# Second graph convolution: output stores and residual loads moved from the sync queue to the scalar queue, with a new schedule for the adjacency reloads

A Trainium2 kernel in raw Bass, reviewed for correctness before it was run.

## The reference

~~~python
import numpy as np
import jax
import jax.numpy as jnp
def _softmax(x, axis=-1):
    return jax.nn.softmax(x, axis=axis)
def _gelu(x):
    return jax.nn.gelu(x, approximate=True)
def _silu(x):
    return jax.nn.silu(x)
def _sigmoid(x):
    return jax.nn.sigmoid(x)
def _layernorm(x, axis=-1, eps=1e-5):
    m = jnp.mean(x, axis=axis, keepdims=True)
    v = jnp.var(x, axis=axis, keepdims=True)
    return (x - m) / jnp.sqrt(v + eps)
def _scatter_add(tgt, idx, src, axis=0):
    return tgt.at[idx].add(src)
def _segment_sum(src, seg, n):
    return jax.ops.segment_sum(src, seg, n)
kernel_name = 'mk_adj_resnorm_d2_adj_512_d5411a'
def setup_inputs(seed: int = 0):
    np.random.seed(seed)
    _w = jnp.asarray
    def _rec_inputs():
        import jax
        import jax.numpy as jnp
        _gk = jax.random.key(seed)
        x = -0.0002928 + 1 * jax.random.normal(jax.random.fold_in(_gk, 1), (4096, 512), jnp.float32)
        _a = jax.random.bernoulli(jax.random.fold_in(_gk, 2), 0.00390625, (4096, 4096))
        _a = jnp.logical_or(_a, jnp.swapaxes(_a, -1, -2))
        _a = jnp.logical_or(_a, jnp.eye(4096, dtype=bool))
        _af = _a.astype(jnp.float32)
        _af = _af * jax.random.uniform(jax.random.fold_in(_gk, 3), (4096, 4096), jnp.float32, 0.05, 5.41998)
        adj = _af
        return x, adj
    x, adj = _rec_inputs()
    def _L0_gnn_setup():
        import jax, jax.numpy as jnp
        import numpy as np
        N = 8192
        D = 512
        key = jax.random.key(seed)
        ks = jax.random.split(key, 6)
        s = 1.0 / np.sqrt(D)
        return {'x': jax.random.normal(ks[0], (N, D), jnp.float32), 'spatial_encoding': jax.random.normal(ks[1], (N, N), jnp.float32), 'edge_encoding': jax.random.normal(ks[2], (N, N), jnp.float32), 'Wq': jax.random.normal(ks[3], (D, D), jnp.float32) * s, 'bq': jnp.zeros((D,), jnp.float32), 'Wk': jax.random.normal(ks[4], (D, D), jnp.float32) * s, 'bk': jnp.zeros((D,), jnp.float32), 'Wv': jax.random.normal(ks[5], (D, D), jnp.float32) * s, 'bv': jnp.zeros((D,), jnp.float32)}
    _L0_gnn_all = _L0_gnn_setup()
    _L0_gnn_in = {k: v for k, v in _L0_gnn_all.items() if k in ('Wq', 'bq', 'Wk', 'bk', 'Wv', 'bv', )}
    del _L0_gnn_all
    def _L1_gnn_setup():
        import jax, jax.numpy as jnp
        import numpy as np
        N, NFEAT, NHID = (10000, 512, 128)
        key = jax.random.key(seed)
        k_x, k_adj, k_w1, k_b1, k_w2, k_b2 = jax.random.split(key, 6)
        x = jax.random.normal(k_x, (N, NFEAT), dtype=jnp.float32)
        adj = jax.random.uniform(k_adj, (N, N), dtype=jnp.float32)
        s1 = 1.0 / np.sqrt(NHID)
        s2 = 1.0 / np.sqrt(NFEAT)
        W1 = jax.random.uniform(k_w1, (NFEAT, NHID), minval=-s1, maxval=s1, dtype=jnp.float32)
        b1 = jax.random.uniform(k_b1, (NHID,), minval=-s1, maxval=s1, dtype=jnp.float32)
        W2 = jax.random.uniform(k_w2, (NHID, NFEAT), minval=-s2, maxval=s2, dtype=jnp.float32)
        b2 = jax.random.uniform(k_b2, (NFEAT,), minval=-s2, maxval=s2, dtype=jnp.float32)
        return {'x': x, 'adj': adj, 'W1': W1, 'b1': b1, 'W2': W2, 'b2': b2}
    _L1_gnn_all = _L1_gnn_setup()
    _L1_gnn_in = {k: v for k, v in _L1_gnn_all.items() if k in ('W1', 'b1', 'W2', 'b2', )}
    del _L1_gnn_all
    return {
        "x": x,
        "adj": adj,
        "L0_gnn_Wq": _L0_gnn_in["Wq"],
        "L0_gnn_bq": _L0_gnn_in["bq"],
        "L0_gnn_Wk": _L0_gnn_in["Wk"],
        "L0_gnn_bk": _L0_gnn_in["bk"],
        "L0_gnn_Wv": _L0_gnn_in["Wv"],
        "L0_gnn_bv": _L0_gnn_in["bv"],
        "L1_gnn_W1": _L1_gnn_in["W1"],
        "L1_gnn_b1": _L1_gnn_in["b1"],
        "L1_gnn_W2": _L1_gnn_in["W2"],
        "L1_gnn_b2": _L1_gnn_in["b2"],
    }
def reference(x, adj, L0_gnn_Wq, L0_gnn_bq, L0_gnn_Wk, L0_gnn_bk, L0_gnn_Wv, L0_gnn_bv, L1_gnn_W1, L1_gnn_b1, L1_gnn_W2, L1_gnn_b2):
    import jax
    import jax.numpy as jnp
    def _L0_gnn_ref(x, spatial_encoding, edge_encoding, Wq, bq, Wk, bk, Wv, bv):
        import jax, jax.numpy as jnp
        import numpy as np
        N = 8192
        D = 512
        q = x @ Wq.T + bq
        k = x @ Wk.T + bk
        v = x @ Wv.T + bv
        scale = 1.0 / jnp.sqrt(jnp.asarray(q.shape[-1], q.dtype))
        a = q @ k.T * scale + spatial_encoding + edge_encoding
        attn = jax.nn.softmax(a, axis=-1)
        return attn @ v
    def _L1_gnn_ref(x, adj, W1, b1, W2, b2):
        import jax, jax.numpy as jnp
        import numpy as np
        N, NFEAT, NHID = (10000, 512, 128)
        h = jax.nn.relu(adj @ (x @ W1) + b1)
        out = adj @ (h @ W2) + b2
        return out
    x = _layernorm(x + _L0_gnn_ref(x, adj, adj, L0_gnn_Wq, L0_gnn_bq, L0_gnn_Wk, L0_gnn_bk, L0_gnn_Wv, L0_gnn_bv), axis=-1)
    x = _layernorm(x + _L1_gnn_ref(x, adj, L1_gnn_W1, L1_gnn_b1, L1_gnn_W2, L1_gnn_b2), axis=-1)
    return x
_drawn_inputs = setup_inputs
def setup_inputs(seed=0):
    import zlib
    import numpy as np
    out = dict(_drawn_inputs(seed))
    spreads = {'L0_gnn_bq': (0.0, 0.396), 'L0_gnn_bk': (0.0, 2.0), 'L0_gnn_bv': (0.0, 0.1)}
    factors = {'L1_gnn_b1': 23.096, 'L1_gnn_b2': 64.0}
    for name, (base, spread) in spreads.items():
        noise = np.random.default_rng([zlib.crc32(name.encode()), seed]).standard_normal(out[name].shape)
        drawn = base * np.exp(spread * noise) if base else spread * noise
        out[name] = jnp.asarray(drawn.astype(out[name].dtype))
    for name, factor in factors.items():
        out[name] = (out[name] * factor).astype(out[name].dtype)
    return out
~~~

## The kernel before

This version passed the check below.

Parts that the change does not touch are left out, as marked.

~~~python
import math
from contextlib import ExitStack
import concourse.bass as bass
from concourse import mybir
F32 = mybir.dt.float32
F16 = mybir.dt.float16
BF16 = mybir.dt.bfloat16
U32 = mybir.dt.uint32
ALU = mybir.AluOpType
ACT = mybir.ActivationFunctionType
AX = mybir.AxisListType.X
ALL_MAX = bass.bass_isa.ReduceOp.max
P = 128
N, D, F = 4096, 512, 128
KD = D // P
NT = N // P
BANK = 512
XG = 4
IW = 256
IT = IW // P
NI = N // IW
NB = N // IW
NS = NI * NB
RING = 20
LAG = NB + 2
EXP_LAG = LAG - 1
STAGE = 3
ADJ_RING = 2
U_BANKS = 2 * IT
EPS = 1e-5
TOP = 2.0 ** 13
TINY = 2.0 ** -40
EXP_BITS = 0x7F800000
LOGIT = 0.5 / math.sqrt(D)
P_UP = 2.0 ** 12
X1_UP = 2.0 ** 10
Y_DOWN = 2.0 ** -18
X1_RING = 8
Y_FIRST = NS + 1
CW = 2 * IW
NC = N // CW
UNITS = NC * NB
UNIT = 2 * IT * IW
RAW_RING = 6
SLOTS = 33
Z_RING = 2
H_BANKS = 3
O_RING = 4
TW = CW // P
ORDER = [list(range(NC)), list(range(NC))[::-1]]
EARLY = 14
Y_LAST = (5, 9)
LEAD = 4
OUT_AT = 1
O_AT = (4, 7, 10, 13)
STATS_DELAY, NORM_DELAY, STORE_DELAY = 1, 5, 7
def unit_plan():
    units, loads, slot_of = [], [], {}
    free = [(0, slot) for slot in range(SLOTS)]
    for conv in range(2):
        for k, ic in enumerate(ORDER[conv]):
            for b in range(NB):
                n = len(units)
                load = None
                if conv == 0 or (ic, b) not in slot_of:
                    after, slot_of[ic, b] = free.pop(0)
                    load = len(loads)
                    loads.append((ic, b, slot_of[ic, b], after))
                units.append((conv, k, ic, b, load))
                if conv or n < UNITS - SLOTS:
                    free.append((n + 1, slot_of.pop((ic, b))))
    split_at = [[] for _ in units]
    for first, end, start, stop in ((EARLY, UNITS, 0, UNITS - 1), (UNITS, len(loads), UNITS + 2, 2 * UNITS - LEAD)):
        for load in range(first, end):
            split_at[start + (load - first) * (stop - start) // (end - first)].append(load)
    own = {u[4]: n for n, u in enumerate(units)}
    for n, ls in enumerate(split_at):
        assert all(loads[l][3] <= n and own[l] >= n for l in ls)
    return units, loads, split_at
def output_plan(delay):
    at = [[] for _ in range(2 * UNITS + 1)]
    for n in range(NT):
        at[min(UNITS + NB * (n // TW + 1) + O_AT[n % TW] + delay, 2 * UNITS)].append(n)
    return at
def gnn_program(nc, x, adj, wq, bq, wk, bk, wv, bv, w1, b1, w2, b2, out, x1_dram, g_dram, at_dram):
    with ExitStack() as ctx:
        def sb(name, shape, dt):
            return ctx.enter_context(nc.sbuf_tensor(name, shape, dt))
        def sem(name):
            return ctx.enter_context(nc.semaphore(name))
        xT = sb("xT", [P, 2, KD * N], F16)
        xv = sb("xv", [P, NT, D], F32)
        ring = sb("ring", [P, RING, BANK], F32)
        gT = sb("gT", [P, 2, 2 * KD * IW], F16)
        adj_in = sb("adj_in", [P, ADJ_RING, IT, 2 * IW], F32)
        stage = sb("stage", [P, STAGE, BANK], F32)
        pT = sb("pT", [P, 2, 2, BANK], F16)
        xr = sb("xr", [P, IT, D], F32)
        run_max = sb("run_max", [P, BANK], F32)
        den = sb("den", [P, BANK], F32)
        fold = sb("fold", [P, IW], F32)
        max_row = sb("max_row", [P, IW], F32)
        ident = sb("ident", [P, P], F32)
        ones = sb("ones", [P, P], F32)
        adj_max = sb("adj_max", [P, NB], F32)
        adj_all = sb("adj_all", [P, NI], F32)
        c_all = sb("c_all", [P, NT], F32)
        bq_c = sb("bq_c", [P, KD], F32)
        bk_c = sb("bk_c", [P, KD], F32)
        gb_c = sb("gb_c", [P, KD], F32)
        b1_c = sb("b1_c", [P, 1], F32)
        x_max = sb("x_max", [P, NT // XG], F32)
        q_max = sb("q_max", [P, IT], F32)
        bn = sb("bn", [P, 6], F32)
        mv = sb("mv", [P, O_RING, 2], F32)
        veps = sb("veps", [P, O_RING], F32)
        rstd = sb("rstd", [P, O_RING], F32)
        h_max = sb("h_max", [P, NC], F32)
        shift = sb("shift", [P, O_RING], F32)
        minus_mean = sb("minus_mean", [P, O_RING], F32)
        names = ["m0", "m1", "m2", "m3", "st_m", "st_wv", "st_w1", "st_gb", "mx_m", "mx_wv", "mx_w1", "mx_gb",
                 "e_m", "e_wv", "e_w1", "s_m", "s_wv", "s_w1", "mx_bv", "st_x", "mx_x", "e_x", "s_x", "k_g", "k_v",
                 "bound", "e_v", "s_v", "e_g", "s_g", "k_gs", "k_u", "k_l", "c0", "t0", "t1", "st_a", "mx_a",
                 "e_a", "s_a", "inv_h", "e_h", "s_h", "inv_z", "minus_half", "minus_one"]
        sc = sb("sc", [P, len(names)], F32)
        col = {name: sc[:, i:i + 1] for i, name in enumerate(names)}
        def cols(first, last):
            return sc[:, names.index(first):names.index(last) + 1]
        def flat(ap):
            return ap.rearrange("p a b -> p (a b)")
        def xt_block(part, k, tile, width=P):
            return xT[:, part, k * N + tile * P:k * N + tile * P + width]
        xt_tiles = [xT[:, part, :].rearrange("p (k n) -> p k n", k=KD) for part in range(2)]
        v_hl = xv[:, :, :].bitcast(F16).rearrange("p t (two d) -> p t two d", two=2)
# ... lines 135 to 161 left out
        split = [a.rearrange("p (two n) -> p two n", two=2) for a in split]
        assert len(split) == SLOTS
        h_hl = y_hl
        ht_place = [hT[:, D * i:D * (i + 1)] for i in range(8)]
        z_f, o_row, w2_s, b2_row = ht_place[0:2], ht_place[2:6], ht_place[6], ht_place[7]
        x1_res = [rest[:, D * i:D * (i + 1)] for i in range(O_RING)]
        bank = [ctx.enter_context(nc.psum_tensor(f"bank{i}", [P, BANK], F32)) for i in range(8)]
        s_bank, a_bank, misc, u_bank = bank[0:2], bank[2], bank[3], bank[4:8]
# ... lines 170 to 174 left out
        o_bank = [bank[6], bank[7], bank[3]]
        d_small, d_wq, d_wk, d_wv, d_w1, d_late, d_x1 = (
            sem(s) for s in ("d_small", "d_wq", "d_wk", "d_wv", "d_w1", "d_late", "d_x1"))
        d_x = [sem(f"d_xgroup{i}") for i in range(NT // XG)]
        d_gout = [sem(f"d_gout{i}") for i in range(2)]
# ... lines 180 to 184 left out
        d_raw = [sem(f"d_raw{i}") for i in range(RAW_RING)]
        d_res = [sem(f"d_res{i}") for i in range(O_RING)]
        d_out = [sem(f"d_out{i}") for i in range(O_RING)]
        p_pre, p_xt, p_v, p_g, p_at, p_qk, p_mt, p_mr, p_pv, p_den, p_x1t, p_y, p_unit, p_ht, p_o = (
            sem("p_" + s) for s in "pre xt v g at qk mt mr pv den x1t y unit ht o".split())
        a_pre, a_xt, a_v, a_gf, a_g, a_at, a_exp, a_p, a_mr, a_w1, a_x1t, a_y, a_unit, a_h, a_ht, a_z, a_o = (
            sem("a_" + s) for s in "pre xt v gf g at exp p mr w1 x1t y unit h ht z o".split())
        v_st, v_sc, v_sx, v_pre, v_xt, v_c, v_vf, v_v, v_g, v_add, v_run, v_fold, v_diag, v_sub, v_p, v_abs = (
# ... lines 193 to 195 left out
        g_id, g_ar, g_den, g_rstd, g_res, g_norm, g_orstd = (sem("g_" + s) for s in "id ar den rstd res norm orstd".split())
        units, loads, split_at = unit_plan()
        block = ctx.enter_context(nc.Block())
        @block.sync
        def _(sp):
# ... lines 201 to 235 left out
            x_chunks = x.rearrange("(i t p) d -> i p t d", t=IT, p=P)
            x1_chunks = x1_dram.rearrange("(i t p) d -> i p t d", t=IT, p=P)
            sp.dma_start(xr[:, :, :], x_chunks[0]).then_inc(d_xr, 16)
            for g in range(2):
                sp.wait_ge(d_gout[g], 32 * (NT // XG // 2))
            def load_raw(l):
                ic, b = loads[l][:2]
                if l >= RAW_RING:
                    sp.wait_ge(a_unit, l - RAW_RING + 1)
                    sp.wait_ge(v_unit, l - RAW_RING + 1)
                sp.dma_start(raw[l % RAW_RING].rearrange("p (i c) -> p i c", i=2),
                             at_dram.rearrange("(c i b) p n -> c b p i n", i=2, b=NB)[ic, b]
                             ).then_inc(d_raw[l % RAW_RING], 16)
            def load_x1(t):
                if t >= X1_RING:
                    sp.wait_ge(p_x1t, t - X1_RING + 1)
                sp.dma_start(x1_in[t % X1_RING], x1_dram[P * t:P * (t + 1), :]).then_inc(d_x1in[t % X1_RING], 16)
            x1_loads = 0
            for s in range(NS + LAG + 4):
                if s < NS:
                    sp.wait_ge(a_at, s + 1)
                    sp.dma_start(at_dram[s], stage[:, s % STAGE, :]).then_inc(d_at[s % STAGE], 16)
                    if s % 2 and s // 2 + ADJ_RING < NS // 2:
                        sp.wait_ge(p_at, s + 1)
                        load_adj(s // 2 + ADJ_RING)
                    i, b = divmod(s, NB)
                    if b == 0 and 1 <= i < NI - 1:
                        sp.wait_ge(p_qk, s)
                        load_gt(i + 1)
                j, b = divmod(s, NB)
                if b == 5 and 2 <= j < NI + 1:
                    sp.wait_ge(v_x1, j - 1)
                    sp.dma_start(x1_chunks[j - 2], xr[:, :, :]).then_inc(d_x1, 16)
                if b == 7 and 2 <= j < NI + 1:
                    sp.wait_ge(d_x1, 16 * (j - 1))
                    sp.dma_start(xr[:, :, :], x_chunks[j - 1]).then_inc(d_xr, 16)
                if s == NS:
                    sp.wait_ge(p_qk, NS)
                    sp.dma_start(w1_raw, w1.rearrange("(k p) f -> p k f", p=P)).then_inc(d_w1, 16)
                    for t in range(X1_RING):
                        load_x1(t)
                    x1_loads = X1_RING
                    for i in range(STAGE):
                        sp.wait_ge(d_at[i], 16 * len(range(i, NS, STAGE)))
                    for l in range(RAW_RING):
                        load_raw(l)
                if NS + LAG - EARLY <= s < NS + LAG:
                    load_raw(RAW_RING + s - (NS + LAG - EARLY))
                if s > Y_FIRST:
                    for _ in range(2):
                        if x1_loads < NT - 2 and (x1_loads < NT - 4 or s >= NS + 7):
                            load_x1(x1_loads)
                            x1_loads += 1
            sp.wait_ge(v_x1, NI)
            sp.dma_start(x1_chunks[NI - 1], xr[:, :, :]).then_inc(d_x1, 16)
            def rows_of(n):
                t = TW * ORDER[1][n // TW] + n % TW
                return slice(P * t, P * (t + 1))
            def load_residual(n):
                sp.dma_start(x1_res[n % O_RING], x1_dram[rows_of(n), :]).then_inc(d_res[n % O_RING], 16)
            def store_output(n):
                sp.wait_ge(a_o, n + 1)
                sp.dma_start(out[rows_of(n), :], o_row[n % O_RING]).then_inc(d_out[n % O_RING], 16)
                if n + O_RING < NT:
                    load_residual(n + O_RING)
            stores = output_plan(STORE_DELAY)
            for n, (conv, k, ic, b, _) in enumerate(units):
                for load in split_at[n]:
                    if load == UNITS + NC:
                        sp.wait_ge(p_ht, NC)
                        sp.dma_start(w2_s, w2[:, :]).then_inc(d_late, 16)
                        sp.dma_start(b2_row, b2.rearrange("(o d) -> o d", o=1).broadcast_to([P, D])).then_inc(d_late, 16)
                    if load + RAW_RING < len(loads):
                        load_raw(load + RAW_RING)
                if n == UNITS:
                    sp.wait_ge(d_x1, 16 * NI)
                    sp.wait_ge(p_y, NT // 2)
                    for tile in range(O_RING):
                        load_residual(tile)
                for tile in stores[n]:
                    store_output(tile)
            for tile in stores[-1]:
                store_output(tile)
            for i in range(O_RING):
                sp.wait_ge(d_out[i], 16 * (NT // O_RING))
        @block.tensor
        def _(pe):
            def product(dst, pairs):
                for i, (ah, al, bh, bl) in enumerate(pairs):
                    pe.matmul(dst, ah, bh, start=(i == 0), stop=False)
                    pe.matmul(dst, ah, bl, start=False, stop=False)
                    last = pe.matmul(dst, al, bh, start=False, stop=(i == len(pairs) - 1))
                return last
            def accumulate(dst, pairs):
                for i, (a, b) in enumerate(pairs):
                    last = pe.matmul(dst, a, b, start=(i == 0), stop=(i == len(pairs) - 1))
                return last
            pe.wait_ge(d_wq, 16)
            pe.wait_ge(d_wk, 16)
            for k in range(KD):
                accumulate(m_bank[k][:, :], [(wq_raw[:, e, P * k:P * (k + 1)], wk_raw[:, e, :]) for e in range(KD)]
                           ).then_inc(p_pre, 1)
            pe.wait_ge(d_small, 16 * 5)
            for k in range(KD):
                last = accumulate(bank[2][:, k:k + 1], [(wk_raw[:, e, P * k:P * (k + 1)], bq_c[:, e:e + 1]) for e in range(KD)])
            last.then_inc(p_pre, 1)
            everywhere = [P, P]
            accumulate(bank[3][:, :], [(bk_c[:, e:e + 1].broadcast_to(everywhere), wq_raw[:, e, :]) for e in range(KD)]
                       ).then_inc(p_pre, 1)
            accumulate(bank[6][:, 0:1], [(bq_c[:, e:e + 1].broadcast_to(everywhere), bk_c[:, e:e + 1]) for e in range(KD)]
                       ).then_inc(p_pre, 1)
            pe.wait_ge(g_id, 2)
            pe.wait_ge(d_wv, 16)
            for k in range(KD):
                if k == 1:
                    pe.wait_ge(v_pre, 3)
                for e in range(KD):
                    last = pe.transpose(wvt_bank[k][:, P * e:P * (e + 1)], wv_raw[:, e, P * k:P * (k + 1)], ident[:, :])
                last.then_inc(p_pre, 1)
            pe.wait_ge(a_pre, 2 * KD)
# ... lines 356 to 365 left out
            for t in range(NT):
# ... lines 367 to 375 left out
                if t % XG == XG - 1:
                    first = t - XG + 1
                    for kk in range(KD):
                        n = KD * (t // XG) + kk
                        if n >= 2:
                            pe.wait_ge(a_gf, n - 1)
                        product(s_bank[n % 2][:, :],
                                [(m_hl[:, 0, k, P * kk:P * (kk + 1)], m_hl[:, 1, k, P * kk:P * (kk + 1)],
                                  xt_block(0, k, first, BANK), xt_block(1, k, first, BANK)) for k in range(KD)]
                                ).then_inc(p_g, 1)
            pe.wait_ge(a_gf, NT // XG * KD)
# ... lines 387 to 420 left out
            def attend(s):
# ... lines 422 to 429 left out
                for t in range(IT):
                    dst = u_bank[IT * (i % 2) + t][:, :]
                    for jj in range(IT):
                        c = IW * jj + P * t
                        ah, al = pT[:, s % 2, 0, c:c + P], pT[:, s % 2, 1, c:c + P]
                        vh, vl = v_hl[:, IT * b + jj, 0, :], v_hl[:, IT * b + jj, 1, :]
                        end = b == NB - 1 and jj == IT - 1
                        pe.matmul(dst, ah, vh, start=(b == 0 and jj == 0), stop=False)
                        pe.matmul(dst, ah, vl, start=False, stop=False)
                        last = pe.matmul(dst, al, vh, start=False, stop=end)
                last.then_inc(p_pv, 1)
            def denominators(i):
                pe.wait_ge(g_den, NB * (i + 1))
                pe.wait_ge(a_mr, min(i + 2, NI))
                for t in range(IT):
                    last = accumulate(misc[:, t:t + 1], [(den[:, IW * jj + P * t:IW * jj + P * (t + 1)], ones[:, 0:1])
                                                         for jj in range(IT)])
                last.then_inc(p_den, 1)
            def x1_transpose(t):
# ... lines 449 to 451 left out
                else:
                    pe.wait_ge(v_x1, NI)
                    src = xr[:, t - (NT - IT), :]
                if t >= 2:
# ... lines 456 to 460 left out
            def y_rows(n):
# ... lines 462 to 468 left out
                for i in range(2):
                    last = product(a_bank[:, F * i:F * (i + 1)],
                                   [(x1T[i][:, 0, P * k:P * (k + 1)], x1T[i][:, 1, P * k:P * (k + 1)],
                                     w1_hl[:, 0, k, :], w1_hl[:, 1, k, :]) for k in range(KD)])
                last.then_inc(p_y, 1)
            for s in range(NS + LAG):
                j, b = divmod(s, NB)
                if s < NS:
                    adj_transpose(s)
                    logits(s)
                if b == 0 and 1 <= j <= NI:
                    max_transpose(j - 1)
                y = s - Y_FIRST
# ... lines 482 to 489 left out
                if s >= LAG:
                    attend(s - LAG)
                if b == 0 and 1 <= j <= NI:
                    max_to_row(j - 1)
                if b == 1 and j >= 2:
                    denominators(j - 2)
            def h_transpose(g):
                pe.wait_ge(v_h, g + 1)
                if g >= H_BANKS:
                    pe.wait_ge(a_ht, g - H_BANKS + 1)
                    pe.wait_ge(v_ht, g - H_BANKS + 1)
                for i in range(TW):
                    last = pe.transpose(ht_bank[g % H_BANKS][:, P * i:P * (i + 1)],
                                        hT[:, CW * g + P * i:CW * g + P * (i + 1)], ident[:, :])
                last.then_inc(p_ht, 1)
            def o_rows(n):
                k, i = divmod(n, TW)
                if i == 0:
                    pe.wait_ge(a_z, k + 1)
# ... lines 509 to 513 left out
            pe.wait_ge(v_r, NT - IT)
            unit_split = {(ic, b): split[slot] for ic, b, slot, _ in loads[:UNITS]}
            outputs = output_plan(0)
            for at, (conv, k, ic, b, load) in enumerate(units):
                if load is not None:
                    pe.wait_ge(a_unit, load + 1)
                    pe.wait_ge(v_unit, load + 1)
                    unit_split[ic, b] = split[loads[load][2]]
                n = NC * conv + k
                if n == 0:
                    if b == Y_LAST[0]:
# ... lines 525 to 533 left out
                if b == 0 and n > NC + 1:
                    pe.wait_ge(a_z, n - NC - 1)
                if conv == 1 and k == 0 and b == 0:
                    for g in range(H_BANKS):
                        h_transpose(g)
                if conv == 1 and k == 0 and b % 2 == 0:
                    pe.wait_ge(a_ht, b // 2 + 1)
                    pe.wait_ge(v_ht, b // 2 + 1)
                dst = acc_bank[n % 2][:, :].rearrange("p (i c) -> p i c", i=2)
                rhs = [unit_split[ic, b][:, part, :].rearrange("p (i j c) -> p i j c", i=2, j=IT) for part in range(2)]
                lhs = (y_hl, h_hl)[conv]
                for jj in range(IT):
                    wh, wl = lhs[:, 0, IT * b + jj, :], lhs[:, 1, IT * b + jj, :]
# ... lines 547 to 550 left out
                last.then_inc(p_unit, 1)
                if conv == 1 and k == 0 and b % 2 == 0 and b // 2 + H_BANKS < NC:
                    h_transpose(b // 2 + H_BANKS)
                for tile in outputs[at]:
                    if tile == 0:
                        pe.wait_ge(d_late, 32)
                        pe.wait_ge(v_r, NT)
                    o_rows(tile)
            for tile in outputs[-1]:
                o_rows(tile)
        @block.scalar
        def _(act):
# ... lines 563 to 588 left out
            act.wait_ge(v_scales, 1)
            for t in range(NT):
                if t + 1 < NT:
                    xt_hi(t + 1)
                if t % XG == 0 and t > 0:
                    g_hi(KD * (t // XG) - 1)
                act.wait_ge(v_vf, t + 1)
                act.wait_ge(v_c, t + 1)
                act.activation(v_hl[:, t, 0, :], v_row[t % 2], ACT.Identity, scale=col["s_v"]).then_inc(a_v, 1)
                if t % XG == XG - 1:
                    for kk in range(KD - 1):
                        g_hi(KD * (t // XG) + kk)
            g_hi(NT // XG * KD - 1)
            def x1_hi(t):
                act.wait_ge(p_x1t, t + 1)
                if t >= 2:
                    act.wait_ge(p_y, t // 2)
                act.activation(x1T[t % 2][:, 0, :], bank[t % 2][:, :], ACT.Copy, scale=X1_UP).then_inc(a_x1t, 1)
            def y_hi(n):
                act.wait_ge(p_y, n + 1)
                act.activation(y_hl[:, 0, 2 * n:2 * n + 2, :], a_bank[:, 0:2 * F].rearrange("p (t f) -> p t f", f=F),
                               ACT.Copy, scale=Y_DOWN).then_inc(a_y, 1)
            def h_out(n):
                act.wait_ge(v_hmax, n + 1)
                act.activation(hT[:, CW * n:CW * (n + 1)], acc_bank[n % 2][:, :], ACT.Relu, bias=b1_c[:, :],
                               scale=col["inv_h"]).then_inc(a_h, 1)
            def h_hi(g):
                act.wait_ge(p_ht, g + 1)
                act.activation(h_hl[:, 0, TW * g:TW * (g + 1), :], ht_bank[g % H_BANKS][:, :].rearrange("p (t f) -> p t f", f=F),
                               ACT.Copy).then_inc(a_ht, 1)
            def o_normalise(n):
                act.wait_ge(g_orstd, n + 1)
                i = n % O_RING
                o = o_row[i]
                act.activation(o, o, ACT.Identity, bias=shift[:, i:i + 1], scale=rstd[:, i:i + 1]).then_inc(a_o, 1)
            def z_out(n):
                act.wait_ge(p_unit, NB * (NC + n + 1))
                if n >= Z_RING:
                    act.wait_ge(p_o, TW * (n - Z_RING + 1))
                act.activation(z_f[n % Z_RING], acc_bank[n % 2][:, :], ACT.Copy, scale=col["inv_z"]).then_inc(a_z, 1)
            def unit_hi(load):
                _, _, slot, after = loads[load]
                if load == 0:
                    act.wait_ge(v_sa, 1)
                act.wait_ge(d_raw[load % RAW_RING], 16 * (load // RAW_RING + 1))
                if 4 <= load < 4 + RING // 2:
                    last = NS - RING + 2 * (load - 4) + 2
                    act.wait_ge(v_p, last)
                    act.wait_ge(g_den, last)
                elif load == 4 + RING // 2:
                    act.wait_ge(p_pv, NS)
                elif load == SLOTS - 1:
                    act.wait_ge(p_x1t, NT)
                    act.wait_ge(d_x1, 16 * NI)
                elif after:
                    act.wait_ge(p_unit, after)
                act.activation(split[slot][:, 0, :], raw[load % RAW_RING], ACT.Copy, scale=col["s_a"]).then_inc(a_unit, 1)
            for s in range(NS + LAG):
                if s < NS:
                    act.wait_ge(p_at, s + 1)
                    if s >= STAGE:
                        act.wait_ge(d_at[s % STAGE], 16 * (s // STAGE))
                        act.wait_ge(v_abs, s - STAGE + 1)
                    elif s == 0:
                        act.wait_ge(v_g, NT // XG * KD)
                        act.wait_ge(v_c, NT)
                    act.activation(stage[:, s % STAGE, :], a_bank[:, :], ACT.Copy).then_inc(a_at, 1)
                y = s - Y_FIRST
                if 0 < y < NT // 2:
                    y_hi(y - 1)
                e = s - EXP_LAG
                if 0 <= e < NS:
                    act.wait_ge(v_sub, e + 1)
                    p = ring[:, e % RING, :]
                    act.activation(p, p, ACT.Exp, scale=2.0).then_inc(a_exp, 1)
                    if e >= 2:
                        act.wait_ge(p_pv, e - 1)
                    act.wait_ge(a_exp, e + 1)
                    act.activation(pT[:, e % 2, 0, :], p, ACT.Copy, scale=P_UP).then_inc(a_p, 1)
                j, b = divmod(s, NB)
                if b == 0 and 1 <= j <= NI:
                    act.wait_ge(p_mr, j)
                    if j >= 2:
                        act.wait_ge(v_sub, NB * (j - 1))
                    act.activation(max_row[:, :], misc[:, 0:IW], ACT.Copy).then_inc(a_mr, 1)
                if s == NS:
                    act.wait_ge(d_w1, 16)
                    act.activation(w1_hl[:, 0, :, :].rearrange("p k f -> p (k f)"), w1_raw, ACT.Identity,
                                   scale=col["s_w1"]).then_inc(a_w1, 1)
                if 0 <= y < NT // 2 - 1:
                    x1_hi(2 * y)
                    x1_hi(2 * y + 1)
                if s >= NS + LAG - EARLY:
                    unit_hi(s - (NS + LAG - EARLY))
            normed = output_plan(NORM_DELAY)
            for n, (conv, k, ic, b, _) in enumerate(units):
                for load in split_at[n]:
                    unit_hi(load)
                if conv == k == 0 and b == Y_LAST[0]:
                    x1_hi(NT - 2)
                    x1_hi(NT - 1)
                if conv == k == 0 and b == Y_LAST[1]:
                    y_hi(NT // 2 - 1)
                if conv == 1 and k == 0 and b == 0:
                    h_out(NC - 1)
                    for g in range(H_BANKS - 1):
                        h_hi(g)
                if conv == 1 and k == 0 and b % 2 == 0 and b // 2 + H_BANKS - 1 < NC:
                    h_hi(b // 2 + H_BANKS - 1)
                if b == OUT_AT and k >= 1:
                    (h_out, z_out)[conv](k - 1)
                for tile in normed[n]:
                    o_normalise(tile)
            z_out(NC - 1)
            for tile in normed[-1]:
                o_normalise(tile)
        @block.vector
        def _(dve):
            chained = [0]
            def link(ins):
                chained[0] += 1
                ins.then_inc(v_chain, 1)
                dve.wait_ge(v_chain, chained[0])
            def abs_max(dst, src):
                return dve.tensor_reduce(dst, src, AX, ALU.max, apply_absolute_value=True)
            def power(dst, src):
                link(dve.tensor_scalar(dst, src, TINY, None, ALU.max))
                link(dve.tensor_scalar(dst.bitcast(U32), dst.bitcast(U32), EXP_BITS, None, ALU.bitwise_and))
            def scale_of(dst, power_of):
                link(dve.reciprocal(dst, power_of))
                link(dve.tensor_scalar(dst, dst, TOP, None, ALU.mult))
            def minus_hi(dst, src, scale, hi):
                return dve.scalar_tensor_tensor(dst, src, scale, hi, ALU.mult, ALU.subtract)
            def group_max(i):
                dve.wait_ge(d_x[i], 16)
                link(abs_max(x_max[:, i:i + 1], flat(xv[:, XG * i:XG * (i + 1), :])))
            dve.wait_ge(d_small, 16 * 5)
            abs_max(col["mx_bv"], bv_row).then_inc(v_st, 1)
            abs_max(col["st_w1"], w1_stat).then_inc(v_st, 1)
            dve.wait_ge(d_wv, 16)
            abs_max(col["st_wv"], flat(wv_raw)).then_inc(v_st, 1)
            for i in range(3):
                group_max(i)
            for k in range(KD):
                dve.wait_ge(p_pre, 1 + k)
                link(abs_max(col[f"m{k}"], m_bank[k][:, :]))
            dve.tensor_reduce(col["st_m"], cols("m0", "m3"), AX, ALU.max).then_inc(v_st, 1)
            group_max(3)
            dve.wait_ge(p_pre, 7)
            link(dve.tensor_scalar(gb_c[:, :], bank[2][:, 0:KD], LOGIT, None, ALU.mult))
            abs_max(col["st_gb"], gb_c[:, :]).then_inc(v_st, 1)
            dve.tensor_copy(c_row, bank[3][:, :]).then_inc(v_pre, 2)
# ... lines 741 to 804 left out
            def halves(ap):
                return ap.rearrange("p (j i) -> p j i", j=IT)
            def subtract_max(e):
                if e % NB == 0:
# ... lines 809 to 825 left out
            def running_max(s):
# ... lines 827 to 830 left out
                if b == 0:
                    return
                before = ring[:, (s - 1) % RING, :] if b == 1 else run_max[:, :]
                dve.tensor_tensor(run_max[:, :], before, ring[:, s % RING, :], ALU.max).then_inc(v_run, 1 + (b == 1))
# ... lines 835 to 886 left out
            def unit_lo(load):
                slot = loads[load][2]
                dve.wait_ge(a_unit, load + 1)
                minus_hi(split[slot][:, 1, :], raw[load % RAW_RING], col["s_a"], split[slot][:, 0, :]).then_inc(v_unit, 1)
            for s in range(NS + LAG + 4):
# ... lines 892 to 905 left out
                if 0 < y < NT // 2:
                    y_lo(y - 1)
                if NS + LAG - EARLY < s <= NS + LAG:
                    unit_lo(s - 1 - (NS + LAG - EARLY))
                if 0 <= y < NT // 2 - 1:
                    x1_lo(2 * y)
# ... lines 912 to 931 left out
            def o_stats(n):
                i = n % O_RING
                o = o_row[i]
                dve.wait_ge(p_o, n + 1)
                dve.wait_ge(g_res, n + 1)
                if n >= O_RING:
                    dve.wait_ge(d_out[n % O_RING], 16 * (n // O_RING))
                dve.tensor_tensor(o, o_bank[n % 3][:, :], x1_res[n % O_RING], ALU.add).then_inc(v_or, 1)
                dve.wait_ge(v_or, n + 1)
                link(dve.bn_stats(bn[:, :], o))
                if n >= O_RING:
                    dve.wait_ge(g_orstd, n - O_RING + 1)
                link(dve.bn_aggr(mv[:, i, :], bn[:, :]))
                dve.tensor_scalar(veps[:, i:i + 1], mv[:, i, 1:2], EPS, None, ALU.add).then_inc(v_ovar, 1)
# ... lines 946 to 952 left out
            def h_lo(g):
                dve.wait_ge(a_ht, g + 1)
                minus_hi(h_hl[:, 1, TW * g:TW * (g + 1), :].rearrange("p t f -> p (t f)"), ht_bank[g % H_BANKS][:, :], 1.0,
                         h_hl[:, 0, TW * g:TW * (g + 1), :].rearrange("p t f -> p (t f)")).then_inc(v_ht, 1)
            measured = output_plan(STATS_DELAY)
            for n, (conv, k, ic, b, _) in enumerate(units):
                for load in split_at[n]:
                    unit_lo(load)
                if conv == k == 0 and b == Y_LAST[0]:
                    x1_lo(NT - 2)
                    x1_lo(NT - 1)
                if conv == k == 0 and b == Y_LAST[1]:
                    y_lo(NT // 2 - 1)
                if conv == 0 and k >= 1 and b == OUT_AT:
                    h_maximum(k - 1)
                if conv == 1 and k == 0 and b == 0:
                    h_maximum(NC - 1)
                    dve.wait_ge(v_hmax, NC)
# ... lines 971 to 978 left out
                    link(dve.tensor_scalar(col["inv_z"], col["e_h"], col["e_a"], 1 / TOP ** 2, ALU.mult, ALU.mult))
                if conv == 1 and k == 0 and b % 2 == 0:
                    if b // 2 + H_BANKS < NC:
                        h_scaled(b // 2 + H_BANKS)
                    if b // 2 + H_BANKS - 1 < NC:
                        h_lo(b // 2 + H_BANKS - 1)
                for tile in measured[n]:
                    o_stats(tile)
            for tile in measured[-1]:
                o_stats(tile)
        @block.gpsimd
        def _(pool):
# ... lines 991 to 1022 left out
            def residual(n):
                pool.wait_ge(d_res[n % O_RING], 16 * (n // O_RING + 1))
                pool.tensor_tensor(x1_res[n % O_RING], x1_res[n % O_RING], b2_row, ALU.add).then_inc(g_res, 1)
            pool.wait_ge(d_late, 32)
            for n in range(3):
                residual(n)
            for n in range(NT):
                i = n % O_RING
                pool.wait_ge(v_ovar, n + 1)
                if n >= O_RING:
                    pool.wait_ge(a_o, n - O_RING + 1)
                pool.tensor_tensor(minus_mean[:, i:i + 1], mv[:, i, 0:1], col["minus_one"], ALU.mult).then_inc(g_norm, 1)
                pool.tensor_tensor(rstd[:, i:i + 1], veps[:, i:i + 1], col["minus_half"], ALU.pow).then_inc(g_norm, 1)
# ... lines 1036 to 1039 left out
_INPUTS = ["x", "adj", "L0_gnn_Wq", "L0_gnn_bq", "L0_gnn_Wk", "L0_gnn_bk", "L0_gnn_Wv", "L0_gnn_bv",
           "L1_gnn_W1", "L1_gnn_b1", "L1_gnn_W2", "L1_gnn_b2"]
def kernel(**inputs):
# ... lines 1043 to 1047 left out
    args = [nc.dram_tensor(name, a.shape, mybir.dt.from_np(a.dtype), kind="ExternalInput").ap() for name, a in arrays.items()]
    out = nc.dram_tensor("out", (N, D), F32, kind="ExternalOutput").ap()
    x1_dram = nc.dram_tensor("x1_dram", (N, D), F32, kind="Internal").ap()
    g_dram = nc.dram_tensor("g_dram", (NI, P, 2 * KD * IW), F16, kind="Internal").ap()
    at_dram = nc.dram_tensor("at_dram", (NS, P, BANK), F32, kind="Internal").ap()
    gnn_program(nc, *args, out, x1_dram, g_dram, at_dram)
    return run_bass_kernel_spmd(nc, [arrays], core_ids=[0]).results[0]["out"]
~~~

## The change

The sync engine should only stream raw adjacency units during the graph convolutions, so that a wait for a finished output tile never holds back the next load. The output stores and the residual prefetches they trigger move to the scalar engine, which already produces the normalised rows. A store follows its normalisation by one unit (`STORE_DELAY` 6), and the first residual loads are issued halfway through the first chunk of the second convolution. The reload plan is split in two, so one unit is converted per step during that first chunk and the rest are spread evenly to the end.

~~~diff
--- before.py
+++ after.py
@@ -52,9 +52,9 @@
 Y_LAST = (5, 9)
 LEAD = 4
 OUT_AT = 1
 O_AT = (4, 7, 10, 13)
-STATS_DELAY, NORM_DELAY, STORE_DELAY = 1, 5, 7
+STATS_DELAY, NORM_DELAY, STORE_DELAY = 1, 5, 6
 def unit_plan():
     units, loads, slot_of = [], [], {}
     free = [(0, slot) for slot in range(SLOTS)]
     for conv in range(2):
@@ -69,9 +69,11 @@
                 units.append((conv, k, ic, b, load))
                 if conv or n < UNITS - SLOTS:
                     free.append((n + 1, slot_of.pop((ic, b))))
     split_at = [[] for _ in units]
-    for first, end, start, stop in ((EARLY, UNITS, 0, UNITS - 1), (UNITS, len(loads), UNITS + 2, 2 * UNITS - LEAD)):
+    busy = UNITS + NB - 2
+    for first, end, start, stop in ((EARLY, UNITS, 0, UNITS - 1), (UNITS, busy, UNITS + 2, UNITS + NB),
+                                    (busy, len(loads), UNITS + NB, 2 * UNITS - LEAD)):
         for load in range(first, end):
             split_at[start + (load - first) * (stop - start) // (end - first)].append(load)
     own = {u[4]: n for n, u in enumerate(units)}
     for n, ls in enumerate(split_at):
@@ -81,8 +83,11 @@
     at = [[] for _ in range(2 * UNITS + 1)]
     for n in range(NT):
         at[min(UNITS + NB * (n // TW + 1) + O_AT[n % TW] + delay, 2 * UNITS)].append(n)
     return at
+def output_rows(n):
+    t = TW * ORDER[1][n // TW] + n % TW
+    return slice(P * t, P * (t + 1))
 def gnn_program(nc, x, adj, wq, bq, wk, bk, wv, bv, w1, b1, w2, b2, out, x1_dram, g_dram, at_dram):
     with ExitStack() as ctx:
         def sb(name, shape, dt):
             return ctx.enter_context(nc.sbuf_tensor(name, shape, dt))
@@ -287,38 +292,16 @@
                             load_x1(x1_loads)
                             x1_loads += 1
             sp.wait_ge(v_x1, NI)
             sp.dma_start(x1_chunks[NI - 1], xr[:, :, :]).then_inc(d_x1, 16)
-            def rows_of(n):
-                t = TW * ORDER[1][n // TW] + n % TW
-                return slice(P * t, P * (t + 1))
-            def load_residual(n):
-                sp.dma_start(x1_res[n % O_RING], x1_dram[rows_of(n), :]).then_inc(d_res[n % O_RING], 16)
-            def store_output(n):
-                sp.wait_ge(a_o, n + 1)
-                sp.dma_start(out[rows_of(n), :], o_row[n % O_RING]).then_inc(d_out[n % O_RING], 16)
-                if n + O_RING < NT:
-                    load_residual(n + O_RING)
-            stores = output_plan(STORE_DELAY)
-            for n, (conv, k, ic, b, _) in enumerate(units):
-                for load in split_at[n]:
+            for ls in split_at:
+                for load in ls:
                     if load == UNITS + NC:
                         sp.wait_ge(p_ht, NC)
                         sp.dma_start(w2_s, w2[:, :]).then_inc(d_late, 16)
                         sp.dma_start(b2_row, b2.rearrange("(o d) -> o d", o=1).broadcast_to([P, D])).then_inc(d_late, 16)
                     if load + RAW_RING < len(loads):
                         load_raw(load + RAW_RING)
-                if n == UNITS:
-                    sp.wait_ge(d_x1, 16 * NI)
-                    sp.wait_ge(p_y, NT // 2)
-                    for tile in range(O_RING):
-                        load_residual(tile)
-                for tile in stores[n]:
-                    store_output(tile)
-            for tile in stores[-1]:
-                store_output(tile)
-            for i in range(O_RING):
-                sp.wait_ge(d_out[i], 16 * (NT // O_RING))
         @block.tensor
         def _(pe):
             def product(dst, pairs):
                 for i, (ah, al, bh, bl) in enumerate(pairs):
@@ -620,8 +603,15 @@
                 act.wait_ge(g_orstd, n + 1)
                 i = n % O_RING
                 o = o_row[i]
                 act.activation(o, o, ACT.Identity, bias=shift[:, i:i + 1], scale=rstd[:, i:i + 1]).then_inc(a_o, 1)
+            def load_residual(n):
+                act.dma_start(x1_res[n % O_RING], x1_dram[output_rows(n), :]).then_inc(d_res[n % O_RING], 16)
+            def store_output(n):
+                act.wait_ge(a_o, n + 1)
+                act.dma_start(out[output_rows(n), :], o_row[n % O_RING]).then_inc(d_out[n % O_RING], 16)
+                if n + O_RING < NT:
+                    load_residual(n + O_RING)
             def z_out(n):
                 act.wait_ge(p_unit, NB * (NC + n + 1))
                 if n >= Z_RING:
                     act.wait_ge(p_o, TW * (n - Z_RING + 1))
@@ -679,9 +669,9 @@
                     x1_hi(2 * y)
                     x1_hi(2 * y + 1)
                 if s >= NS + LAG - EARLY:
                     unit_hi(s - (NS + LAG - EARLY))
-            normed = output_plan(NORM_DELAY)
+            normed, stored = output_plan(NORM_DELAY), output_plan(STORE_DELAY)
             for n, (conv, k, ic, b, _) in enumerate(units):
                 for load in split_at[n]:
                     unit_hi(load)
                 if conv == k == 0 and b == Y_LAST[0]:
@@ -696,13 +686,23 @@
                 if conv == 1 and k == 0 and b % 2 == 0 and b // 2 + H_BANKS - 1 < NC:
                     h_hi(b // 2 + H_BANKS - 1)
                 if b == OUT_AT and k >= 1:
                     (h_out, z_out)[conv](k - 1)
+                if conv == 1 and k == 0 and b == NB // 2:
+                    act.wait_ge(d_x1, 16 * NI)
+                    act.wait_ge(p_y, NT // 2)
+                    for tile in range(O_RING):
+                        load_residual(tile)
                 for tile in normed[n]:
                     o_normalise(tile)
+                for tile in stored[n]:
+                    store_output(tile)
             z_out(NC - 1)
-            for tile in normed[-1]:
+            for tile in range(normed[-1][0], NT):
                 o_normalise(tile)
+                store_output(tile)
+            for i in range(O_RING):
+                act.wait_ge(d_out[i], 16 * (NT // O_RING))
         @block.vector
         def _(dve):
             chained = [0]
             def link(ins):
~~~

## The check

The check is the build for the chip, then a run in the instruction-level simulator with its race detector on. The run must end, and the outputs must be finite and agree with the reference within bounds. The ways it can end:

A. it passes
B. a data race: two accesses to the same memory (SBUF, PSUM or DRAM) that nothing orders, a PSUM bank conflict among them
C. a semaphore race: a wait that different increments can meet, or an increment or clear that is not ordered with a wait and can change what the wait sees
D. deadlock or hang: instructions wait on each other for ever, whether the build finds the cycle, the simulator stops, or the run times out
E. NaN or inf turns up in an output or on the way
F. wrong values: finite, but they differ from the reference by more than the check allows
G. a read of memory that was never written or still holds another tile's data, or an access out of bounds
H. the build refuses the kernel: no space, an operand or instruction that the hardware rules do not allow, or a check of the builder such as low-precision accumulation
I. the chip stops the program with an error

## The review, before the run

Constants: NB = 16, NC = 8, UNITS = 128, TW = 4, NT = 32, O_RING = 4. There are 256 units, and `output_plan` returns 257 lists. The last list, index 256, is the tail.

**Reload plan.** The second convolution makes 95 loads, 128 to 222.
- With `busy = 142`, load 128+m sits at position 130+m for m = 0..13. Its `after` is 129+m, so `loads[l][3] <= n` holds.
- Load 142+j sits at 144 + 4j//3, with `after` 143+j and own unit at least 174+j. The last load is at position 250 for unit 255, so both asserts pass.
- Scalar at position n waits for `p_unit` ≥ n-1 or less. PE needs `a_ht` ≥ b/2+1, which scalar supplied four positions earlier. There is no cycle here.

**`load == UNITS + NC`.** Sync waits for `p_ht` ≥ 8. PE issues the eighth transpose after unit 136, and nothing before it needs load 142's raw data. Safe.

**`x1_res` first fill.** Scalar waits for `d_x1` ≥ 256 and `p_y` ≥ 16, the same two waits sync had, only later. Nothing needs tile 0's residual before unit 148. Safe as far as the shown lines go.

**`x1_res` reuse.** `store_output(n)` refills slot n%4 after `a_o` ≥ n+1. That follows `g_orstd`, then `v_ovar`, then the DVE add that read the slot. Ordered.

**`o_row` reuse.** DVE waits for `d_out[n % O_RING]` ≥ 16·(n//4) before writing. The store waits for `a_o`, so the asynchronous DMA reads completed data. Ordered.

**Shared semaphores.** Successive DMAs on one `d_res[i]` or `d_out[i]` are separated by pool's or DVE's wait on the earlier one. No ambiguous count.

**The tail on scalar deserves the least trust.** Position of tile n is 128 + 16·(n//4+1) + O_AT[n%4] + delay, capped at 256.

| tile | base | normalise (+5) | store (+6) |
|---|---|---|---|
| 25 | 247 | 252 | 253 |
| 26 | 250 | 255 | 256 |
| 27 | 253 | 256 (capped) | 256 (capped) |

The loop over `units` runs positions 0 to 255, so tile 26 is normalised inside the loop by `normed[255]`. Its store is in `stored[256]`, which the loop never reaches.

The tail is `for tile in range(normed[-1][0], NT)`. `normed[-1]` is [27, 28, 29, 30, 31], so the tail starts at 27. `stored[-1]` is [26, 27, ..., 31], and nothing iterates over it. `store_output(26)` is never issued. The old sync code did walk `stores[-1]`, so tile 26 was covered there.

Consequences:
- `store_output(26)` is also the only caller of `load_residual(30)`. `d_res[2]` receives tiles 2, 6, ..., 26, seven loads or 112. Pool's `residual(30)` waits for 16·(30//4+1) = 128 and never passes.
- `o_stats(30)` on DVE waits for `g_res` ≥ 31 and for `d_out[2]` ≥ 112. Only tiles 2 to 22 stored through slot 2, giving 96. Neither wait can be met.
- Scalar therefore blocks at `o_normalise(30)` or earlier, depending on where pool's hidden lines place `residual(n + 3)`. Its final wait `d_out[2]` ≥ 128 is also out of reach.

No other engine issues these DMAs after the change, so nothing rescues the count. The run stops with pool, DVE and scalar waiting. The missing rows of `out` would stay unwritten, but the program never ends to show them.

Numerics, layouts and row indices are unchanged: `output_rows` is the old `rows_of`. No race is visible before the tail.

Chances: A 3%, B 2%, C 1%, D 91%, E 0.5%, F 1%, G 1%, H 0.3%, I 0.2%.

Forecast: D.

## The result

The version deadlocked.

~~~text
DeadlockException: Deadlock detected!
simulate(): machine quiescent with 7 timeline(s) still parked — deadlock:
  core 0 I-21115: parked on SemWait { wait: SyncWait { sync_type: semaphore, id: 216, ant_name: Some("g_orstd"), wait_mode: sem_ge_imm, wait_value: Some(29), wait_reg: None }, receive_overhead_ns: 8 }
  core 0 I-21117: parked on DeviceAcquire { device: Engine { engine: Activation, component: WAIT_STAGE }, role: OTHER, parts: DeviceParts { mask: 65535, mode: 0 } }
  core 0 I-26596: parked on SemWait { wait: SyncWait { sync_type: semaphore, id: 214, ant_name: Some("g_res"), wait_mode: sem_ge_imm, wait_value: Some(31), wait_reg: None }, receive_overhead_ns: 11 }
  core 0 I-27673: parked on SemWait { wait: SyncWait { sync_type: semaphore, id: 141, ant_name: Some("d_res2"), wait_mode: sem_ge_imm, wait_value: Some(128), wait_reg: None }, receive_overhead_ns: 35 }
  core 0 I-27675: parked on DeviceAcquire { device: Engine { engine: Pool, component: WAIT_STAGE }, role: OTHER, parts: DeviceParts { mask: 65535, mode: 0 } }
  core 0 I-27708: parked on SemWait { wait: SyncWait { sync_type: semaphore, id: 97, ant_name: Some("barrier_Pool_Activation_PE_DVE_SP_release"), wait_mode: sem_ge_imm, wait_value: Some(1), wait_reg: None }, receive_overhead_ns: 12 }
  core 0 I-27712: parked on SemWait { wait: SyncWait { sync_type: semaphore, id: 97, ant_name: Some("barrier_Pool_Activation_PE_DVE_SP_release"), wait_mode: sem_ge_imm, wait_value: Some(1), wait_reg: None }, receive_overhead_ns: 0 }
  Core 0: PL is stuck at I-27673 (TensorTensor, kernel.py:1025): d_res2 (Sem141) is 112 and must be >= 128. Everything found on this core that adds to it has run; ACT I-21061 (DMACopy, kernel.py:608) is the last in program order.
  Core 0: ACT is stuck at I-21115 (Activation, kernel.py:606): g_orstd (Sem216) is 28 and must be >= 29. PL I-27679 (TensorTensor, kernel.py:1037) would add 1, but comes 4 instructions after I-27673, where PL is stuck; 3 more instructions would add to it.
  Core 0: PE is stuck at I-27708 (EventSemaphore, just after kernel.py:494): barrier_Pool_Activation_PE_DVE_SP_release (Sem97) is 0 and must be >= 1. PL I-27715 (EventSemaphore) would add 4, but comes 21 instructions after I-27673, where PL is stuck.
  Core 0: DVE is stuck at I-26596 (EventSemaphore, just before kernel.py:939): g_res (Sem214) is 30 and must be >= 31. PL I-27673 (TensorTensor, kernel.py:1025) would add 1, but PL is stuck at it; 1 more instruction would add to it.
[cut]
~~~

## The repair

A later version passed the same check. Against the failing version:

~~~diff
--- before.py
+++ after.py
@@ -691,20 +691,21 @@
                     act.wait_ge(d_x1, 16 * NI)
                     act.wait_ge(p_y, NT // 2)
                     for tile in range(O_RING):
                         load_residual(tile)
                 for tile in normed[n]:
                     o_normalise(tile)
                 for tile in stored[n]:
                     store_output(tile)
             z_out(NC - 1)
-            for tile in range(normed[-1][0], NT):
-                o_normalise(tile)
+            for tile in stored[-1]:
+                if tile in normed[-1]:
+                    o_normalise(tile)
                 store_output(tile)
             for i in range(O_RING):
                 act.wait_ge(d_out[i], 16 * (NT // O_RING))
         @block.vector
         def _(dve):
             chained = [0]
             def link(ins):
                 chained[0] += 1
                 ins.then_inc(v_chain, 1)
~~~

## Why

**The fault.** The scalar tail walks the wrong list:

`for tile in range(normed[-1][0], NT):`

It issues the remaining stores from the list of late normalisations, although stores follow a plan that lies one unit later. `output_plan` caps positions at 2 * UNITS = 256, and the loop over `units` visits 0 to 255. Everything in list 256 is left to the tail.

Tile 26 has base 128 + 16·7 + 10 = 250. With `NORM_DELAY` 5 it is normalised at 255, inside the loop. With `STORE_DELAY` 6 its store falls in `stored[256]`, which the loop never reaches. Tile 27 has base 253, and both of its positions are capped to 256. So `normed[-1]` is [27, ..., 31] and `stored[-1]` is [26, ..., 31]. The tail starts at 27, and `store_output(26)` is never issued.

That call did two things: it stored the tile to `out`, and it called `load_residual(30)` through `n + O_RING`.

**How the message arises.** `d_res[2]` collects loads for tiles 2, 6, 10, 14, 18, 22 and 26, which is seven times 16, or 112. Pool's `residual(30)` waits for 16 * (30 // 4 + 1) = 128. The tool says exactly this: "d_res2 (Sem141) is 112 and must be >= 128. Everything found on this core that adds to it has run". No cycle is needed, because the increment does not exist in the program.

The other engines then stop behind Pool.
- Pool stands at the `TensorTensor` of `residual(30)`. Its next addition to `g_orstd` comes four instructions later, in Pool's own order.
- Scalar has normalised and stored tile 27 in the tail. It now stands at `o_normalise(28)`, which waits for `g_orstd` ≥ 29 and sees 28.
- DVE stands in `o_stats(30)` at its wait for `g_res` ≥ 31 and sees 30, because Pool's stuck instruction would supply the 31st.
- PE has finished its own work and waits at the closing barrier, whose release Pool would give after the stuck instruction.

**The repair.** `for tile in stored[-1]:` makes the tail visit 26 to 31. `if tile in normed[-1]:` keeps tile 26 from being normalised a second time. Tile 26 is stored, `load_residual(30)` is issued, and `d_res[2]` reaches 128. The final `d_out[2]` count also becomes eight stores, or 128. This is a cure, since the missing transfers are now made. The repair changes nothing else.

**Not involved.** The new reload plan, `output_rows`, and the place of the first residual loads all stay in the passing version. The change of `STORE_DELAY` from 7 to 6 is not the cause either: at 7, tile 26's store would be capped into the same list. A store delay equal to `NORM_DELAY` would put it at 255, inside the loop (not run).

**Not settled.** Pool's lines 1036 to 1039 are left out. That `residual(30)` precedes tile 28's addition to `g_orstd` is read from the tool's instruction order. The tool text is also cut at the end.

## On a chip

The program would hang on a chip as well: no instruction raises `d_res[2]` from 112 to 128, so the wait in `residual(30)` can never be met. This rests on the code and the tool's count; the Trainium skill, in "Debugging Trainium Hangs", lists an unsatisfiable semaphore wait among the causes of kernel-level hangs. A run on a chip is not shown.

## The review in hindsight

The review was right in cause and letter. The deciding step was to write out the capped positions of tiles 25, 26 and 27 under both delays and compare the two tail lists: "`normed[-1]` is [27, 28, 29, 30, 31], so the tail starts at 27. `stored[-1]` is [26, 27, ..., 31], and nothing iterates over it."

It then followed the second effect of the missing call, `load_residual(30)`, to the count of 112 against 128. That settled deadlock. Its second count, `d_out[2]` at 96 against the 112 that `o_stats(30)` waits for, shows that the missing store alone would also have stopped the run.

It left open where scalar would stop ("at `o_normalise(30)` or earlier"), since Pool's order depends on lines left out. The run showed `o_normalise(28)`, which that wording allows. One slip changed nothing: scalar supplies `a_ht` four positions earlier only from b = 4 on; for b = 0 and b = 2 it does so at position 128.

## What to carry to other kernels

When a schedule with several delays is capped at the end of a loop, write out each delay's final list: the item that falls inside the loop under one delay and past it under another is the one a shared tail can lose or handle twice. When work moves to another engine, check that each list the old code drained is still drained. If a skipped call also starts a prefetch, count that semaphore's increments against its last wait, since the loss may show as a hang on a later item.
